# A change to a kernel

A Trainium2 kernel in raw Bass. Each change is traced through the code before it is run; then its result is given, and at the end why.

## The inputs

From the reference program:

~~~python
kernel_name = 'mk_gnn_ffn_d1_gnn_r16_b48b6b'
~~~

The reference program's inputs, by name, type and shape:

~~~text
x: float32 [3125, 256]
src: int32 [53125]
dst: int32 [53125]
edge_attr_256: float32 [53125, 256]
L0_gnn_W_fwd: float32 [256, 1024]
L0_gnn_b_fwd: float32 [256]
L0_gnn_W_back: float32 [256, 1024]
L0_gnn_b_back: float32 [256]
L0_gnn_gamma: float32 [256]
L0_gnn_beta: float32 [256]
L0_ffn_router_w: float32 [32, 256]
L0_ffn_router_b: float32 [32]
L0_ffn_W1: float32 [32, 256, 64]
L0_ffn_b1: float32 [32, 64]
L0_ffn_W2: float32 [32, 64, 256]
L0_ffn_b2: float32 [32, 256]
~~~

## The kernel

This version passes the check below. Parts that the changes do not touch are left out, as marked.

~~~python
import concourse.bass as bass
from concourse import mybir
from contextlib import ExitStack
F32, I32, U16, BF16 = mybir.dt.float32, mybir.dt.int32, mybir.dt.uint16, mybir.dt.bfloat16
ALU = mybir.AluOpType
ACT = mybir.ActivationFunctionType
AX = mybir.AxisListType
P = 128
N, D = 3125, 256
E = 53125
RP, RC = 125, 425
NBLK = (N + P - 1) // P
TAIL = N - (NBLK - 1) * P
UNROLL = 4
TILES = -(-((E + NBLK * (P - 1)) // P) // UNROLL) * UNROLL
GROUPS = TILES // UNROLL
SLOTS = P * TILES
SW = 3 * D + 1
# ... lines 19 to 24 stand in the diff
NONE = -1048576.0
# ... lines 26 to 32 stand in the diff
            return ctx.enter_context(nc.sbuf_tensor(name, [rows, cols], dt))
        def sem(name):
            return ctx.enter_context(nc.semaphore(name))
        def dram(name, shape, dt=F32):
            return nc.dram_tensor(name, shape, dt, kind="Internal").ap()
        h_dram = dram("h_rows", (NBLK * P, D))
        to_dram = dram("to_table", (SLOTS + E, 3), I32)
        from_dram = dram("from_table", (SLOTS, 3), I32)
        xs_dram = dram("rows_by_expert", (FT * P, D))
        ys_dram = dram("outputs_by_expert", (FT * P, D))
        arena = sb("arena", NBLK * SB)
# ... lines 44 to 49 stand in the diff
            v = arena[:, a:a + words]
            return v if dt == F32 else v.bitcast(dt)
        x_sb = carve(NBLK * D)
# ... lines 53 to 58 left out
        ones_r = carve(RC)
        rank = carve(2 * RC)
        pos = carve(RC)
# ... lines 62 to 70 stand in the diff
        step_t = carve(TILES)
# ... lines 72 to 77 stand in the diff
        X = sb("X", 2 * UNROLL * 2 * D)
        PROH = sb("PROH", 2 * 2 * (D + 1) + 2 * 2 * P)
        PR = PROH[:, 0:2 * 2 * (D + 1)]
        OH = PROH[:, 2 * 2 * (D + 1):]
        stage = PROH[:, 0:SB]
        idx = sb("idx", 2 * 2 * 2, I32)
# ... lines 84 to 96 stand in the diff
        t_init = table[:, :]
        w_raw = X[:, 0:2 * 2 * 4 * D]
        Xv = X[:, :].rearrange("p (d u w) -> p d u w", d=2, u=UNROLL)
        PRv = PR.rearrange("p (d u w) -> p d u w", d=2, u=2)
        OHv = OH.rearrange("p (d u w) -> p d u w", d=2, u=2)
        IDv = idx[:, :].rearrange("p (h u f) -> p h u f", h=2, u=2)
        RG = ring[:, :].rearrange("p (u f) -> p u f", u=UNROLL)
# ... lines 104 to 113 stand in the diff
        rw_raw = rows[0:NX, 3 * NX:3 * NX + D]
        lg = rows[:, 400:400 + NX]
        mx8 = rows[:, 440:448]
        mi8 = rows[:, 448:456].bitcast(mybir.dt.uint32)
        eid = rows[:, 460:460 + NBLK]
# ... lines 119 to 122 left out
        tile_e = rows[0:1, 820:820 + 2 * FT]
        tile_ei = rows[0:1, 940:940 + 3 * FT].bitcast(I32)
        M = w_gnn[:, 0:NX * NBLK]
# ... lines 126 to 135 stand in the diff
        meta_id = sem("meta_id")
        v_step = sem("v_step")
        std_ready, var_ready = sem("std_ready"), sem("var_ready")
# ... lines 139 to 150 left out
        from_out, to_out, tables_done = sem("from_out"), sem("to_out"), sem("tables_done")
        disorder_ready, disorder_sum = sem("disorder_ready"), sem("disorder_sum")
        tb_done, td_done, te_done = sem("tb_done"), sem("td_done"), sem("te_done")
        flag_ready = sem("flag_ready")
# ... lines 155 to 162 stand in the diff
        rhs_ready = [[sem(f"rhs_ready_{d}_{u}") for u in range(UNROLL)] for d in range(2)]
        mm_done = [[sem(f"mm_done_{d}_{u}") for u in range(UNROLL)] for d in range(2)]
        summed = [sem(f"summed_{d}") for d in range(2)]
# ... lines 166 to 193 stand in the diff
            for i, k in ((FROM, src), (TO, dst)):
                sp.dma_start(keys[0:RP, i * RC:(i + 1) * RC],
                             k.rearrange("(p c) -> p c", c=RC)).then_inc(keys_in, 16)
# ... lines 197 to 247 left out
            for r, v in ((bf_r, b_fwd), (bb_r, b_back), (ga_r, gamma), (be_r, beta), (rb_r, router_b)):
# ... lines 249 to 255 stand in the diff
                b1_v = b1.rearrange("(a c e) n -> a c e n", a=1, e=2)
                for e in range(2):
# ... lines 258 to 261 left out
                    sp.dma_start(S[0:NH, 0:NX // 2, at_e + 2 * NH:at_e + W_LEN], w2_v[:, :, e, :]).then_inc(ffw_in, 16)
                    sp.dma_start(S[NH:NH + 1, 0:NX // 2, at_e + 2 * NH:at_e + W_LEN],
# ... lines 264 to 287 stand in the diff
        @block.gpsimd
        def _(g):
            g.memset(x_sb.rearrange("p (b d) -> p b d", b=NBLK)[:, NBLK - 1, :], 0.0).then_inc(const_ready, 1)
# ... lines 291 to 332 left out
            def gathers(gather_edges):
                with g.Fori(1, GROUPS + 1) as k1:
                    for u in range(UNROLL):
# ... lines 336 to 348 left out
                        for f, table_rows in ((0, edge), (1, h_dram)):
                            g.indirect_dma_start(
                                out=Xv[:, FROM, u, (1 - f) * D:(2 - f) * D], out_offset=None,
                                in_=table_rows[:, :], in_offset=bass.IndirectOffsetOnAxis(
                                    ap=IDv[:, u // 2, u % 2, f:f + 1], axis=0)).then_inc(got[FROM][u], 16)
            with g.If(sorted_reg == 1):
# ... lines 355 to 360 stand in the diff
                n = P if b < NBLK - 1 else TAIL
# ... lines 362 to 369 stand in the diff
                    g.wait_ge(out_done[b % 4], 16 * (b // 4))
                g.indirect_dma_start(
                    out=yg[0:n, b % 4, :], out_offset=None, in_=ys_dram[:, :],
                    in_offset=bass.IndirectOffsetOnAxis(ap=slot_xi[0:n, b:b + 1], axis=0)).then_inc(y_in[b % 4], 16)
# ... lines 374 to 379 stand in the diff
                a.wait_ge(wt_ready, i + 1)
                a.activation(w_gnn[:, i * 2 * D:(i + 1) * 2 * D], ps[1 + i % 3][:, 0:2 * D], ACT.Copy).then_inc(wt_read, 1)
# ... lines 382 to 387 stand in the diff
                    if u % 2 == 0:
                        for w in (u, u + 1):
                            a.wait_ge(mm_done[FROM][w], k1)
                        a.activation(IDv[:, u // 2], tb[:, bass.ds(k * UNROLL + u, 2), 0:2],
# ... lines 392 to 434 stand in the diff
            def done(ins):
                steps[0] += 1
                ins.then_inc(v_step, 1)
                v.wait_ge(v_step, steps[0])
            for d in range(2):
                v.nop().then_inc(summed[d], 2)
# ... lines 441 to 450 stand in the diff
            cnt = sm(4)
            for d in (FROM, TO):
                kd, bi, li = (t[0:RP, d * RC:(d + 1) * RC] for t in (keys, blk_i, low_i))
# ... lines 454 to 457 left out
                with v.Fori(0, NBLK) as b:
                    v.tensor_scalar(member[0:RP, bass.ds(b * RC, RC)], bh,
                                    iota_f[0:RP, bass.ds(b, 1)], 0.0, ALU.is_equal, ALU.add,
                                    accum_out=cnt[0:RP, bass.ds(b + d * NBLK, 1)]).then_inc(cmp_done[d], 1)
                v.wait_ge(cmp_done[d], NBLK)
# ... lines 463 to 469 stand in the diff
                c25 = slice(d * NBLK, (d + 1) * NBLK)
# ... lines 471 to 566 left out
            v.nop().then_inc(h_ready, 1)
            v.wait_ge(w_in, 32)
            wr = w_raw.rearrange("p (d o i) -> p (d o) i", d=2, o=2)
# ... lines 570 to 582 stand in the diff
                    tile_blk_i[0:1, bass.ds(k * 2 * UNROLL, 2 * UNROLL)], engines=[mybir.EngineType.DVE],
                    min_val=0, max_val=NBLK - 1,
                    skip_runtime_bounds_check_because="a count of at most NBLK - 1 comparisons that hold")
                def operands(u):
                    for d in range(2):
                        if u >= 2:
                            v.wait_ge(mm_done[d][u - 2], k1 + 1)
                        else:
                            v.wait_ge(mm_done[d][u + 2], k1)
                        if d == TO:
                            v.wait_ge(key_ready[u], k1)
# ... lines 594 to 603 stand in the diff
                        else:
# ... lines 605 to 620 left out
            v.nop().then_inc(loop_done, 1)
            v.wait_ge(rows_in, 16 * 6)
# ... lines 623 to 693 stand in the diff
            eb = eid.rearrange("p (a b) -> p a b", a=1).broadcast_to([P, NX, NBLK])
            done(v.tensor_tensor(Mv, ib, eb, ALU.is_equal))
# ... lines 696 to 743 left out
            done(v.tensor_copy(tp[:, :, 1], te))
# ... lines 745 to 767 stand in the diff
                for u in range(UNROLL):
# ... lines 769 to 778 stand in the diff
                pe.wait_ge(cmp_done[d], NBLK)
                nc.tensor.matmul(tot_ps[d], ones_m[0:RP, :], cnt[0:RP, d * NBLK:(d + 1) * NBLK], start=True, stop=True)
# ... lines 781 to 787 left out
            for i in range(6):
                if i >= 3:
                    pe.wait_ge(wt_read, i - 2)
                for j in range(2):
                    d, kk = (2 * i + j) // 6, (2 * i + j) % 6
                    col = kk * P if kk < 4 else (kk + 2) * P
                    for o in range(2):
                        last = nc.tensor.transpose(ps[1 + i % 3][:, (2 * j + o) * P:(2 * j + o + 1) * P],
# ... lines 796 to 798 left out
            with pe.Fori(1, GROUPS + 1) as k1:
# ... lines 800 to 806 stand in the diff
                        nc.tensor.matmul(acc[:, 512:SW], OHv[:, d, u % 2, :], PRv[:, d, u % 2, :], start=True,
                                         stop=True).then_inc(mm_done[d][u], 1)
            pe.wait_ge(loop_done, 1)
            pe.wait_ge(rows_in, 16 * 6)
            for kk in range(2):
                last = nc.tensor.transpose(ps[3][:, 512 + kk * NX:512 + (kk + 1) * NX],
# ... lines 813 to 845 stand in the diff
                nc.tensor.matmul(ps[0][:, i * 512:i * 512 + half], before[:, :], M[:, i * half:(i + 1) * half],
                                 start=True, stop=True)
                last = nc.tensor.matmul(ps[1][:, i * 512:i * 512 + half], ones_m[:, :], M[:, i * half:(i + 1) * half],
                                        start=True, stop=True)
            last.then_inc(ranks_ready, 1)
# ... lines 851 to 888 stand in the diff
# ... lines 889 to 903 left out
~~~

## The check

Each version is built for the chip and then run in the instruction-level simulator with its race detector on. The run must end, and the outputs must be finite and agree with the reference within bounds. A version can fail by a data race, a semaphore race, a deadlock, NaN or inf, wrong values, a read of memory that it has not written, or a refusal by the build. The simulator fills memory that was never written with NaN and refuses most reads of bytes that still belong to an earlier tile. The race detector takes semaphore waits and drains, with what follows from them, as order. Queue order serves between TensorE's matmuls and transposes, except in the row-tile case below; on another engine it does not order a compute instruction's write after an earlier compute instruction's read, whatever the distance. It also counts as data races, when nothing orders them, two engines on one PSUM bank and 32-partition quadrant, reads included; two matmuls from different row tiles of one tiling mode into one bank and quadrant; and two Pool instructions in which different Q7 cores both read or both write the same 16 partitions, the cores being counted from each operand's start partition. A wait on an engine's compute instruction covers its earlier compute instructions. Most reads of SBUF or PSUM bytes last written under another tensor's name are refused, padding included.

## Change 1, to the kernel above

~~~diff
--- before.py
+++ after.py
@@ -19,6 +19,7 @@
 SB = 2 * SW
 NX, NH, SLOPE, EPS = 32, 64, 0.01, 1e-5
 FT = (N + NX * (P - 1)) // P
+ES = 4
 W_AT = 2 * D
 W_LEN = 2 * NH + D
 B1_AT = W_AT + 2 * W_LEN
@@ -26,7 +27,7 @@
 TO, FROM = 0, 1
 def gnn_ffn(nc, x, src, dst, edge, w_fwd, b_fwd, w_back, b_back, gamma, beta,
             router_w, router_b, w1, b1, w2, b2, out):
-    assert RP * RC == E and FT % 2 == 0 and B1_AT + 2 * NH <= SB and NX // 2 <= NBLK
+    assert RP * RC == E and FT % ES == 0 and B1_AT + 2 * NH <= SB and NX // 2 <= NBLK
     ctx = ExitStack()
     with ctx:
         def sb(name, cols, dt=F32, rows=P):
@@ -44,6 +45,7 @@
         at = [0]
         def carve(cols, dt=F32):
             words = cols if dt in (F32, I32) else (cols + 1) // 2
+            assert at[0] + words <= NBLK * SB
             a = at[0]
             at[0] = a + words
             assert at[0] <= NBLK * SB
@@ -62,9 +64,7 @@
         pos_i = carve(RC, I32)
         row_i = carve(RC, I32)
         col_i = carve(RC, I32)
-        slot_id = carve(2 * RC, I32)
         member = carve(NBLK * RC, U16)
-        meta = carve(2 * RC * 3, I32)
         to_init = carve(TILES * 3, I32)
         tile_n = carve(TILES)
         tile_b = carve(2 * TILES)
@@ -72,6 +72,9 @@
         delta_t = carve(TILES)
         rows_f = carve(2 * TILES)
         sorted_f = carve(4)
+        at[0] = SCATTERED = NBLK * SB - 2 * RC * 4
+        slot_id = carve(2 * RC, I32)
+        meta = carve(2 * RC * 3, I32)
         S = arena[:, :].rearrange("p (b w) -> p b w", b=NBLK)
         w_gnn = sb("w_gnn", 2 * 6 * D)
         table = sb("table", TILES * 3, I32)
@@ -84,13 +87,14 @@
         ring = sb("ring", UNROLL * 3, I32)
         late = sb("late", UNROLL)
         key_to = sb("key_to", UNROLL)
+        dist = sb("dist", 2 * P)
         first_e = sb("first_e", TILES)
         neg_blk = sb("neg_blk", TILES)
         iota_f = sb("iota_f", P)
         ident = sb("ident", P)
         before = sb("before", P)
         ones_m = sb("ones_m", P)
-        small = sb("small", 18 * 2 * NBLK)
+        small = sb("small", 18 * 2 * NBLK + 1)
         tile_blk_i = sb("tile_blk_i", 2 * TILES, I32, 1)
         tile_rows_i = sb("tile_rows_i", 2 * TILES, I32, 1)
         flag_i = sb("flag_i", 1, I32, 1)
@@ -104,10 +108,10 @@
         def sm(i, cols=2 * NBLK, dt=F32):
             v = small[:, i * 2 * NBLK:i * 2 * NBLK + cols]
             return v if dt == F32 else v.bitcast(dt)
+        eps_c = small[:, 18 * 2 * NBLK:]
         ST = X[:, 0:2 * 6 * P].rearrange("p (d k n) -> p d k n", d=2, k=6)
         free = X[:, 2 * 6 * P:]
-        v_a, v_h, xin, xn_c, xT = (free[:, i * D:(i + 1) * D] for i in range(5))
-        bf_r, bb_r, ga_r, be_r = (free[:, (5 + i) * D:(6 + i) * D] for i in range(4))
+        v_a, bf_r, bb_r, ga_r, be_r, xn_c, xT = (free[:, i * D:(i + 1) * D] for i in range(7))
         rows = table[:, :].bitcast(F32)
         rb_r = rows[:, 0:NX]
         rwT = rows[:, NX:3 * NX]
@@ -126,10 +130,10 @@
         R1 = w_gnn[:, NX * NBLK:2 * NX * NBLK]
         R2 = w_gnn[:, 2 * NX * NBLK:3 * NX * NBLK]
         R3 = w_gnn[0:1, 0:FT * (NX - 1)]
-        xt2, xT2, y2 = (X[:, i * 2 * D:(i + 1) * 2 * D].rearrange("p (s w) -> p s w", s=2) for i in range(3))
-        h2 = X[:, 6 * D:6 * D + 2 * NH].rearrange("p (s w) -> p s w", s=2)
-        hT2 = X[:, 7 * D:7 * D + 2 * P].rearrange("p (s w) -> p s w", s=2)
-        yg = X[:, 8 * D:12 * D].rearrange("p (s w) -> p s w", s=4)
+        xt2, xT2, y2 = (X[:, i * ES * D:(i + 1) * ES * D].rearrange("p (s w) -> p s w", s=ES) for i in range(3))
+        h2 = X[:, 12 * D:12 * D + ES * NH].rearrange("p (s w) -> p s w", s=ES)
+        hT2 = X[:, 13 * D:13 * D + ES * P].rearrange("p (s w) -> p s w", s=ES)
+        yg = xT2
         ps = [ctx.enter_context(nc.psum_tensor(f"ps{i}", [P, 1024], F32)) for i in range(4)]
         x_in, keys_in, next_in, w_in = sem("x_in"), sem("keys_in"), sem("next_in"), sem("w_in")
         const_ready = sem("const_ready")
@@ -155,8 +159,9 @@
         table_in = sem("table_in")
         wsum_ready, wt_ready, wt_read = sem("wsum_ready"), sem("wt_ready"), sem("wt_read")
         meta_in = [sem(f"meta_in{u}") for u in range(UNROLL)]
-        late_done = [sem(f"late_done{u}") for u in range(UNROLL)]
+        late_done = sem("late_done")
         key_ready = [sem(f"key_ready{u}") for u in range(UNROLL)]
+        dist_ready, oh_ready = sem("dist_ready"), sem("oh_ready")
         idx_ready = [sem(f"idx_ready{h}") for h in range(2)]
         edges_in = [sem(f"edges_in{u}") for u in range(UNROLL)]
         got = [[sem(f"got_{d}_{u}") for u in range(UNROLL)] for d in range(2)]
@@ -166,28 +171,33 @@
         loop_done = sem("loop_done")
         rows_in = sem("rows_in")
         staged, sT_ready, st_copied = sem("staged"), [sem(f"sT_ready{d}") for d in range(2)], [sem(f"st_copied{d}") for d in range(2)]
-        agg_ready, agg_read, hx_in = sem("agg_ready"), sem("agg_read"), sem("hx_in")
+        agg_ready, agg_read, hx_in, xb_ready = sem("agg_ready"), sem("agg_read"), sem("hx_in"), sem("xb_ready")
         rwT_ready, rwT_copied = sem("rwT_ready"), sem("rwT_copied")
-        a_step, block_done, x1_done = sem("a_step"), sem("block_done"), sem("x1_done")
-        res_done, x1_stat, lg_done, mx_done = sem("res_done"), sem("x1_stat"), sem("lg_done"), sem("mx_done")
+        block_done, x1_done, lg_done, mx_done = sem("block_done"), sem("x1_done"), sem("lg_done"), sem("mx_done")
+        msg_done = [sem(f"msg_done{i}") for i in range(4)]
+        r_sum, r_stat, r_std, r_rstd = sem("r_sum"), sem("r_stat"), sem("r_std"), sem("r_rstd")
+        scaled, x1_sum, x1_stat, x1_std, x1_rstd = (
+            sem(n) for n in ("scaled", "x1_sum", "x1_stat", "x1_std", "x1_rstd"))
         xn_staged, xT_ready, xT_copied, logits_ready = sem("xn_staged"), sem("xT_ready"), sem("xT_copied"), sem("logits_ready")
         picked, r_step = sem("picked"), sem("r_step")
         ffw_in = sem("ffw_in")
         onehot_ready, ranks_ready = sem("onehot_ready"), sem("ranks_ready")
         slots_x_ready, xs_out = sem("slots_x_ready"), sem("xs_out")
-        xt_in = [sem(f"xt_in{s}") for s in range(2)]
+        xt_in = [sem(f"xt_in{s}") for s in range(ES)]
         f_xT, f_xTc, f_h, f_hc, f_hT, f_hTc, f_o, f_oc = (
-            [sem(f"{n}{s}") for s in range(2)]
-            for n in ("f_xT", "f_xTc", "f_h", "f_hc", "f_hT", "f_hTc", "f_o", "f_oc"))
-        ys_out = [sem(f"ys_out{s}") for s in range(2)]
+            sem(n) for n in ("f_xT", "f_xTc", "f_h", "f_hc", "f_hT", "f_hTc", "f_o", "f_oc"))
+        ys_out = [sem(f"ys_out{s}") for s in range(ES)]
         tiles_known = sem("tiles_known")
         ones_row = sem("ones_row")
         y_in = [sem(f"y_in{s}") for s in range(4)]
-        out_ready = [sem(f"out_ready{s}") for s in range(4)]
+        out_ready = sem("out_ready")
         out_done = [sem(f"out_done{s}") for s in range(4)]
         tot_ps = [ps[d][:, 0:NBLK] for d in range(2)]
         base_ps = [ps[d][:, 512:512 + NBLK] for d in range(2)]
         dis_ps = ps[2][:, 512:513]
+        DEPTH = 6
+        def has(i, lag):
+            return not isinstance(i, int) or 0 <= i - lag < NBLK
         block = ctx.enter_context(nc.Block())
         @block.sync
         def _(sp):
@@ -249,7 +259,7 @@
                 sp.dma_start(r, v.rearrange("(a n) -> a n", a=1).broadcast_to([P, v.shape[0]])).then_inc(rows_in, 16)
             sp.dma_start(rw_raw, router_w[:, :]).then_inc(rows_in, 16)
             def weights():
-                sp.wait_ge(block_done, NX // 2)
+                sp.wait_ge(x1_done, NX // 2)
                 w1_v = w1.rearrange("(c e) (k p) h -> p c e k h", e=2, p=P)
                 w2_v = w2.rearrange("(c e) h n -> h c e n", e=2)
                 b2_v = b2.rearrange("(a c e) n -> a c e n", a=1, e=2)
@@ -264,24 +274,27 @@
                                  b2_v[:, :, e, :]).then_inc(ffw_in, 16)
                     sp.dma_start(S[0:1, 0:NX // 2, B1_AT + e * NH:B1_AT + (e + 1) * NH],
                                  b1_v[:, :, e, :]).then_inc(ffw_in, 16)
-            with sp.Fori(1, NBLK) as b1_:
+            def rows_of(b1_):
                 b = b1_ - 1
-                sp.wait_ge(x1_done, b1_)
-                sp.dma_start(v_h, h_dram[bass.ds(b * P, P), :]).then_inc(hx_in, 16)
-                sp.dma_start(xin, x[bass.ds(b * P, P), :]).then_inc(hx_in, 16)
-            sp.wait_ge(x1_done, NBLK)
-            sp.dma_start(v_h, h_dram[(NBLK - 1) * P:NBLK * P, :]).then_inc(hx_in, 16)
-            sp.dma_start(xin[0:TAIL, :], x[(NBLK - 1) * P:N, :]).then_inc(hx_in, 16)
+                n = TAIL if isinstance(b, int) else P
+                sp.wait_ge(xb_ready, b1_)
+                sp.wait_ge(staged, b1_)
+                sp.dma_start(arena[:, bass.ds(b * SB + D, D)], h_dram[bass.ds(b * P, P), :]).then_inc(hx_in, 16)
+                sp.dma_start(arena[0:n, bass.ds(b * SB + 2 * D, D)], x[bass.ds(b * P, n), :]).then_inc(hx_in, 16)
+            with sp.Fori(1, NX // 2 + 5) as b1_:
+                rows_of(b1_)
             weights()
+            with sp.Fori(NX // 2 + 5, NBLK) as b1_:
+                rows_of(b1_)
+            rows_of(NBLK)
             sp.wait_ge(xs_out, 16 * NBLK)
-            with sp.Fori(1, FT // 2 + 1) as k1:
-                k = k1 - 1
-                for s in range(2):
-                    sp.wait_ge(f_xT[s], k1)
-                    sp.dma_start(xt2[:, s, :], xs_dram[bass.ds((2 * k + s) * P, P), :]).then_inc(xt_in[s], 16)
+            with sp.Fori(0, FT // ES) as k:
+                for s in range(ES):
+                    sp.wait_ge(f_xT, ES * k + s + 1)
+                    sp.dma_start(xt2[:, s, :], xs_dram[bass.ds((ES * k + s) * P, P), :]).then_inc(xt_in[s], 16)
             for b in range(NBLK):
                 n = P if b < NBLK - 1 else TAIL
-                sp.wait_ge(out_ready[b % 4], b // 4 + 1)
+                sp.wait_ge(out_ready, b + 1)
                 sp.dma_start(out[b * P:b * P + n, :], yg[0:n, b % 4, :]).then_inc(out_done[b % 4], 16)
             for s in range(4):
                 sp.wait_ge(out_done[s], 16 * len(range(s, NBLK, 4)))
@@ -355,6 +368,13 @@
                 gathers(False)
             with g.If(sorted_reg == 0):
                 gathers(True)
+            g.wait_ge(rows_in, 16 * 6)
+            g.nop().then_inc(xb_ready, 1)
+            with g.Fori(1, NBLK + 1) as b1_:
+                b = b1_ - 1
+                xb = arena[:, bass.ds(b * SB + 2 * D, D)]
+                g.wait_ge(hx_in, 32 * b1_)
+                g.tensor_tensor(xb, xb, be_r, ALU.add).then_inc(xb_ready, 1)
             g.wait_ge(xs_init, 16 * (D // P))
             g.wait_ge(slots_x_ready, 1)
             for b in range(NBLK):
@@ -362,8 +382,8 @@
                 g.indirect_dma_start(
                     out=xs_dram[:, :], out_offset=bass.IndirectOffsetOnAxis(ap=slot_xi[0:n, b:b + 1], axis=0),
                     in_=S[0:n, b, D:2 * D], in_offset=None).then_inc(xs_out, 16)
-            for s in range(2):
-                g.wait_ge(ys_out[s], 16 * (FT // 2))
+            for s in range(ES):
+                g.wait_ge(ys_out[s], 16 * (FT // ES))
             for b in range(NBLK):
                 n = P if b < NBLK - 1 else TAIL
                 if b >= 4:
@@ -374,6 +394,7 @@
         @block.scalar
         def _(a):
             a.nop().then_inc(st_copied[0], 1)
+            a.nop().then_inc(xT_copied, 1)
             a.wait_ge(var_ready, 1)
             a.activation(sm(1, NBLK), sm(0, NBLK), ACT.Sqrt).then_inc(std_ready, 1)
             for i in range(6):
@@ -382,6 +403,7 @@
             tb = table[:, :].rearrange("p (t f) -> p t f", f=3)
             a.wait_ge(table_in, 16)
             a.wait_ge(flag_ready, 1)
+            tbf = table[:, :].bitcast(F32)
             with a.Fori(1, GROUPS + 1) as k1:
                 k = k1 - 1
                 for u in range(UNROLL):
@@ -392,43 +414,74 @@
                                      ACT.Copy).then_inc(idx_ready[u // 2], 1)
                     a.wait_ge(meta_in[u], 16 * k1)
                     a.activation(late[:, u:u + 1], RG[:, u, 0:1], ACT.Relu, scale=-1.0,
-                                 bias=first_e[:, bass.ds(k * UNROLL + u, 1)]).then_inc(late_done[u], 1)
-                    a.wait_ge(late_done[u], k1)
+                                 bias=first_e[:, bass.ds(k * UNROLL + u, 1)]).then_inc(late_done, 1)
+                    a.wait_ge(late_done, k * UNROLL + u + 1)
                     a.activation(key_to[:, u:u + 1], late[:, u:u + 1], ACT.Identity, scale=-4096.0,
                                  bias=RG[:, u, 2:3].bitcast(F32)).then_inc(key_ready[u], 1)
+                for u in range(UNROLL):
+                    if u >= 2:
+                        a.wait_ge(mm_done[FROM][u - 2], k1 + 1)
+                    else:
+                        a.wait_ge(mm_done[FROM][u + 2], k1)
+                    a.activation(dist[:, (u % 2) * P:(u % 2 + 1) * P], iota_f[:, :], ACT.Square,
+                                 bias=tbf[:, bass.ds((k * UNROLL + u) * 3 + 2, 1)]).then_inc(dist_ready, 1)
+                    a.wait_ge(dist_ready, k * UNROLL + u + 1)
+                    a.activation(OHv[:, FROM, u % 2, :], dist[:, (u % 2) * P:(u % 2 + 1) * P], ACT.Relu, scale=-1.0,
+                                 bias=ones_m[:, 0:1]).then_inc(oh_ready, 1)
             a.wait_ge(loop_done, 1)
-            with a.Fori(1, NBLK + 1) as b1_:
-                b = b1_ - 1
-                a.wait_ge(sT_ready[1], b1_)
-                a.activation(stage, arena[:, bass.ds(b * SB, SB)], ACT.Copy).then_inc(staged, 1)
-                a.wait_ge(sT_ready[0], b1_ + 1)
-                a.wait_ge(agg_ready, b1_)
-                a.activation(ST[:, 0], ps[0][:, 0:6 * P].rearrange("p (k n) -> p k n", k=6),
-                             ACT.Copy).then_inc(st_copied[0], 1)
-                for i in range(2):
-                    a.wait_ge(var_ready, 2 * b + i + 2)
-                    a.activation(sm(3, 1), sm(2, 1), ACT.Sqrt).then_inc(std_ready, 1)
-                a.wait_ge(block_done, b1_)
-                a.wait_ge(xT_ready, b1_)
-                a.activation(xn_c, arena[:, bass.ds(b * SB + D, D)], ACT.Copy).then_inc(xn_staged, 1)
-                a.wait_ge(xT_ready, b1_ + 1)
-                a.activation(xT, ps[2][:, 512:512 + 2 * P], ACT.Copy).then_inc(xT_copied, 1)
-            def evacuate(k1):
-                for s in range(2):
-                    a.wait_ge(f_xT[s], k1 + 1)
-                    a.activation(xT2[:, s, :], ps[2 * s][:, 0:2 * P], ACT.Copy).then_inc(f_xTc[s], 1)
-                for s in range(2):
-                    a.wait_ge(f_h[s], k1)
-                    a.activation(h2[:, s, :], ps[2 * s][:, 512:512 + NH], ACT.Relu).then_inc(f_hc[s], 1)
-            def store(k1):
-                for s in range(2):
-                    a.wait_ge(f_oc[s], k1 + 1)
-                    a.dma_start(ys_dram[bass.ds(((k1 - 1) * 2 + s) * P, P), :], y2[:, s, :]).then_inc(ys_out[s], 16)
-            evacuate(1)
-            with a.Fori(1, FT // 2) as k1:
-                evacuate(k1 + 1)
-                store(k1)
-            store(FT // 2)
+            def turn(i):
+                if has(i, 0):
+                    b = i
+                    a.wait_ge(sT_ready[1], b + 1)
+                    a.activation(stage, arena[:, bass.ds(b * SB, SB)], ACT.Copy).then_inc(staged, 1)
+                if has(i, 3):
+                    b = i - 3
+                    a.wait_ge(x1_stat, b + 1)
+                    a.activation(sm(2, 1), sm(12, 2)[:, 1:2], ACT.Sqrt, bias=eps_c).then_inc(x1_std, 1)
+                if has(i, 2):
+                    b = i - 2
+                    a.wait_ge(r_stat, b + 1)
+                    a.activation(sm(0, 1), sm(13, 2)[:, 1:2], ACT.Sqrt, bias=eps_c).then_inc(r_std, 1)
+                if has(i, 0):
+                    b = i
+                    a.wait_ge(sT_ready[0], b + 2)
+                    a.activation(ST[:, 0], ps[0][:, 0:6 * P].rearrange("p (k n) -> p k n", k=6),
+                                 ACT.Copy).then_inc(st_copied[0], 1)
+                if has(i, 5):
+                    b = i - 5
+                    a.wait_ge(xT_ready, b + 2)
+                    a.wait_ge(logits_ready, b + 1)
+                    a.activation(xT, ps[2][:, 512:512 + 2 * P], ACT.Copy).then_inc(xT_copied, 1)
+                if has(i, 4):
+                    b = i - 4
+                    a.wait_ge(block_done, b + 1)
+                    a.wait_ge(xT_ready, b + 1)
+                    a.activation(xn_c, arena[:, bass.ds(b * SB + D, D)], ACT.Copy).then_inc(xn_staged, 1)
+            for i in range(DEPTH):
+                turn(i)
+            with a.Fori(DEPTH, NBLK) as i:
+                turn(i)
+            for i in range(NBLK, NBLK + DEPTH):
+                turn(i)
+            def rows_back(k):
+                for s in range(ES):
+                    a.wait_ge(f_xT, ES * (k + 1) + s + 1)
+                    a.activation(xT2[:, s, :], ps[s][:, 0:2 * P], ACT.Copy).then_inc(f_xTc, 1)
+            def hidden(k):
+                for s in range(ES):
+                    a.wait_ge(f_h, ES * k + s + 1)
+                    a.activation(h2[:, s, :], ps[s][:, 512:512 + NH], ACT.Relu).then_inc(f_hc, 1)
+            def store(k):
+                for s in range(ES):
+                    a.wait_ge(f_oc, ES * (k + 1) + s + 1)
+                    a.dma_start(ys_dram[bass.ds((ES * k + s) * P, P), :], y2[:, s, :]).then_inc(ys_out[s], 16)
+            rows_back(0)
+            hidden(0)
+            with a.Fori(1, FT // ES) as k:
+                rows_back(k)
+                hidden(k)
+                store(k - 1)
+            store(FT // ES - 1)
         @block.vector
         def _(v):
             steps = [0]
@@ -441,10 +494,9 @@
                 v.nop().then_inc(pick_done[d], 1)
             v.nop().then_inc(st_copied[1], 1)
             v.nop().then_inc(agg_read, 1)
-            v.nop().then_inc(x1_done, 1)
             v.nop().then_inc(picked, 1)
-            for s in range(2):
-                v.nop().then_inc(f_oc[s], 1)
+            v.nop().then_inc(f_oc, ES)
+            done(v.memset(eps_c, EPS))
             v.wait_ge(const_ready, 15)
             mt = meta.rearrange("p (d c f) -> p d c f", d=2, f=3)
             tile_f, tend, off = sm(7), sm(14), sm(15)
@@ -463,7 +515,7 @@
                 done(v.tensor_copy(mt[0:RP, d, :, 1], keys[0:RP, (1 - d) * RC:(2 - d) * RC]))
                 if d == FROM:
                     done(v.tensor_scalar(li, kd, P - 1, None, ALU.bitwise_and))
-                    done(v.tensor_copy(mt[0:RP, d, :, 2].bitcast(F32), li))
+                    done(v.tensor_scalar(mt[0:RP, d, :, 2].bitcast(F32), li, -1.0, None, ALU.mult))
                 else:
                     done(v.tensor_copy(mt[0:RP, d, :, 2].bitcast(F32), kd))
                     v.nop().then_inc(meta_ready, 1)
@@ -570,13 +622,13 @@
             for part in range(2):
                 w = wr[:, :, part * D:(part + 1) * D]
                 v.tensor_tensor(w, w, wr[:, :, 2 * D:3 * D], ALU.add).then_inc(wsum_ready, 1)
-            v.wait_ge(tables_done, 1)
             v.wait_ge(h_out, 16)
             v.wait_ge(init_out, 32)
             v.wait_ge(linear_out, 16)
-            done(v.memset(arena[:, :], 0.0))
+            done(v.memset(arena[:, 0:SCATTERED], 0.0))
+            v.wait_ge(tables_done, 1)
+            done(v.memset(arena[:, SCATTERED:], 0.0))
             v.wait_ge(table_in, 16)
-            tbf = table[:, :].bitcast(F32)
             with v.Fori(1, GROUPS + 1) as k1:
                 k = k1 - 1
                 _, blocks = nc.values_load_multi_w_load_instructions(
@@ -594,10 +646,6 @@
                             v.tensor_scalar(OHv[:, d, u % 2, :], iota_f[:, :], key_to[:, u:u + 1],
                                             neg_blk[:, bass.ds(k * UNROLL + u, 1)],
                                             ALU.subtract, ALU.is_equal).then_inc(rhs_ready[d][u], 1)
-                        else:
-                            v.tensor_scalar(OHv[:, d, u % 2, :], iota_f[:, :],
-                                            tbf[:, bass.ds((k * UNROLL + u) * 3 + 2, 1)], None,
-                                            ALU.is_equal).then_inc(rhs_ready[d][u], 1)
                         if d == TO:
                             v.wait_ge(got[d][u], 16 * k1)
                             v.wait_ge(edges_in[u], 16 * k1)
@@ -623,71 +671,86 @@
             v.wait_ge(rwT_ready, 1)
             done(v.tensor_copy(rwT, ps[3][:, 512:512 + 2 * NX]))
             v.nop().then_inc(rwT_copied, 1)
-            PER = 15
-            def project(b, b1_, b2_):
-                n = [0]
-                def then(ins, own=None):
-                    if own is None:
-                        n[0] += 1
-                        ins.then_inc(a_step, 1)
-                        v.wait_ge(a_step, b * PER + n[0])
-                    else:
-                        ins.then_inc(own, 1)
-                        v.wait_ge(const_ready, 15)
-                        v.wait_ge(own, b2_ if own is x1_done else b1_)
-                v.wait_ge(agg_ready, b1_)
-                v.wait_ge(sT_ready[1], b2_)
-                v.tensor_copy(ST[:, 1], ps[1][:, 0:6 * P].rearrange("p (k n) -> p k n", k=6)).then_inc(st_copied[1], 1)
-                cf = arena[:, bass.ds(b * SB + SW - 1, 1)]
-                cb = arena[:, bass.ds(b * SB + 2 * SW - 1, 1)]
-                x1 = arena[:, bass.ds(b * SB, D)]
-                xn = arena[:, bass.ds(b * SB + D, D)]
-                then(v.tensor_tensor(sm(16, 1), cf, cb, ALU.add))
-                then(v.tensor_scalar(sm(16, 1), sm(16, 1), 1.0, None, ALU.max))
-                then(v.reciprocal(sm(16, 1), sm(16, 1)))
-                v.wait_ge(agg_ready, b2_)
-                then(v.scalar_tensor_tensor(v_a, bf_r, cf, ps[2][:, 0:D], ALU.mult, ALU.add))
-                v.nop().then_inc(agg_read, 1)
-                then(v.scalar_tensor_tensor(v_a, bb_r, cb, v_a, ALU.mult, ALU.add))
-                then(v.tensor_scalar(v_a, v_a, sm(16, 1), None, ALU.mult))
-                then(v.scalar_tensor_tensor(v_a, v_a, SLOPE, v_a, ALU.mult, ALU.max))
-                v.wait_ge(hx_in, 32 * b1_)
-                then(v.tensor_tensor(v_a, v_a, v_h, ALU.add))
-                then(v.bn_stats(sm(17, 6), v_a), res_done)
-                then(v.bn_aggr(sm(17, 12)[:, 8:10], sm(17, 6)))
-                v.tensor_scalar(sm(2, 1), sm(17, 12)[:, 9:10], EPS, None, ALU.add).then_inc(var_ready, 1)
-                v.wait_ge(std_ready, 2 * b + 2)
-                then(v.reciprocal(sm(16, 2)[:, 1:2], sm(3, 1)))
-                then(v.tensor_scalar(v_a, v_a, sm(17, 12)[:, 8:9], sm(16, 2)[:, 1:2], ALU.subtract, ALU.mult))
-                then(v.tensor_tensor(v_a, v_a, ga_r, ALU.mult))
-                then(v.tensor_tensor(v_a, v_a, be_r, ALU.add))
-                then(v.tensor_tensor(x1, v_a, xin, ALU.add), x1_done)
-                then(v.bn_stats(sm(17, 6), x1), x1_stat)
-                then(v.bn_aggr(sm(17, 12)[:, 8:10], sm(17, 6)))
-                v.tensor_scalar(sm(2, 1), sm(17, 12)[:, 9:10], EPS, None, ALU.add).then_inc(var_ready, 1)
-                v.wait_ge(std_ready, 2 * b + 3)
-                then(v.reciprocal(sm(16, 2)[:, 1:2], sm(3, 1)))
-                v.tensor_scalar(xn, x1, sm(17, 12)[:, 8:9], sm(16, 2)[:, 1:2], ALU.subtract,
-                                ALU.mult).then_inc(block_done, 1)
-                assert n[0] == PER
-            def route(b, b1_):
-                v.wait_ge(logits_ready, b1_)
-                v.tensor_tensor(lg, ps[3][:, 0:NX], rb_r, ALU.add).then_inc(lg_done, 1)
-                v.wait_ge(const_ready, 15)
-                v.wait_ge(lg_done, b1_)
-                v.max(mx8, lg).then_inc(mx_done, 1)
-                v.wait_ge(const_ready, 15)
-                v.wait_ge(mx_done, b1_)
-                v.max_index(mi8, mx8, lg).then_inc(r_step, 1)
-                v.wait_ge(r_step, b1_)
-                v.tensor_copy(eid[:, bass.ds(b, 1)], mi8[:, 0:1]).then_inc(picked, 1)
-            project(0, 1, 2)
-            with v.Fori(1, NBLK) as b:
-                b2_ = v.snap(b + 2)
-                b1_ = v.snap(b + 1)
-                project(b, b1_, b2_)
-                route(b - 1, b)
-            route(NBLK - 1, NBLK)
+            rinv = sm(1, NBLK)
+            done(v.tensor_tensor(rinv, S[:, :, SW - 1], S[:, :, 2 * SW - 1], ALU.add))
+            done(v.tensor_scalar(rinv, rinv, 1.0, None, ALU.max))
+            done(v.reciprocal(rinv, rinv))
+            def col(t, c, n=1):
+                return t[:, bass.ds(c, n)]
+            def turn(i):
+                if has(i, 6):
+                    b = i - 6
+                    b1_ = b + 1 if isinstance(b, int) else v.snap(b + 1)
+                    v.wait_ge(picked, b1_)
+                    v.wait_ge(logits_ready, b1_ + 1)
+                    v.tensor_tensor(lg, ps[3][:, 0:NX], rb_r, ALU.add).then_inc(lg_done, 1)
+                    v.wait_ge(const_ready, 15)
+                    v.wait_ge(lg_done, b1_)
+                    v.max(mx8, lg).then_inc(mx_done, 1)
+                    v.wait_ge(const_ready, 15)
+                    v.wait_ge(mx_done, b1_)
+                    v.max_index(mi8, mx8, lg).then_inc(r_step, 1)
+                    v.wait_ge(r_step, b1_)
+                    v.tensor_copy(col(eid, b), mi8[:, 0:1]).then_inc(picked, 1)
+                if has(i, 1):
+                    b = i - 1
+                    v.wait_ge(agg_ready, b + 1)
+                    v.scalar_tensor_tensor(v_a, bf_r, col(arena, b * SB + SW - 1), ps[2][:, 0:D],
+                                           ALU.mult, ALU.add).then_inc(agg_read, 1)
+                if has(i, 0):
+                    v.wait_ge(sT_ready[1], i + 2)
+                    v.tensor_copy(ST[:, 1], ps[1][:, 0:6 * P].rearrange("p (k n) -> p k n", k=6)).then_inc(st_copied[1], 1)
+                if has(i, 3):
+                    b = i - 3
+                    b1_ = b + 1 if isinstance(b, int) else v.snap(b + 1)
+                    v.wait_ge(x1_std, b1_)
+                    v.reciprocal(sm(17, 1), sm(2, 1)).then_inc(x1_rstd, 1)
+                    v.wait_ge(x1_rstd, b1_)
+                    v.tensor_scalar(col(arena, b * SB + D, D), col(arena, b * SB, D), sm(12, 1), sm(17, 1),
+                                    ALU.subtract, ALU.mult).then_inc(block_done, 1)
+                if has(i, 2):
+                    b = i - 2
+                    b1_ = b + 1 if isinstance(b, int) else v.snap(b + 1)
+                    x1 = col(arena, b * SB, D)
+                    v.wait_ge(r_std, b1_)
+                    v.reciprocal(sm(16, 1), sm(0, 1)).then_inc(r_rstd, 1)
+                    v.scalar_tensor_tensor(x1, x1, sm(13, 1), ga_r, ALU.subtract, ALU.mult).then_inc(scaled, 1)
+                    v.wait_ge(r_rstd, b1_)
+                    v.wait_ge(scaled, b1_)
+                    v.scalar_tensor_tensor(x1, x1, sm(16, 1), col(arena, b * SB + 2 * D, D),
+                                           ALU.mult, ALU.add).then_inc(x1_done, 1)
+                    v.wait_ge(const_ready, 15)
+                    v.wait_ge(x1_done, b1_)
+                    v.bn_stats(sm(11, 6), x1).then_inc(x1_sum, 1)
+                    v.wait_ge(const_ready, 15)
+                    v.wait_ge(x1_sum, b1_)
+                    v.bn_aggr(sm(12, 2), sm(11, 6)).then_inc(x1_stat, 1)
+                if has(i, 1):
+                    b = i - 1
+                    b1_ = b + 1 if isinstance(b, int) else v.snap(b + 1)
+                    at_b = b * SB if isinstance(b, int) else v.snap(b * SB)
+                    r = col(arena, at_b, D)
+                    v.wait_ge(agg_read, b + 2)
+                    v.scalar_tensor_tensor(v_a, bb_r, col(arena, at_b + 2 * SW - 1), v_a,
+                                           ALU.mult, ALU.add).then_inc(msg_done[1], 1)
+                    v.wait_ge(msg_done[1], b1_)
+                    v.scalar_tensor_tensor(v_a, v_a, SLOPE, v_a, ALU.mult, ALU.max).then_inc(msg_done[2], 1)
+                    v.wait_ge(xb_ready, b + 2)
+                    v.wait_ge(msg_done[2], b1_)
+                    v.scalar_tensor_tensor(r, v_a, col(rinv, b), col(arena, at_b + D, D),
+                                           ALU.mult, ALU.add).then_inc(msg_done[3], 1)
+                    v.wait_ge(const_ready, 15)
+                    v.wait_ge(msg_done[3], b1_)
+                    v.bn_stats(sm(10, 6), r).then_inc(r_sum, 1)
+                    v.wait_ge(const_ready, 15)
+                    v.wait_ge(r_sum, b1_)
+                    v.bn_aggr(sm(13, 2), sm(10, 6)).then_inc(r_stat, 1)
+            for i in range(DEPTH):
+                turn(i)
+            with v.Fori(DEPTH, NBLK) as i:
+                turn(i)
+            for i in range(NBLK, NBLK + DEPTH + 1):
+                turn(i)
             v.wait_ge(picked, NBLK + 1)
             Mv = M.rearrange("p (e b) -> p e b", e=NX)
             ib = iota_f[:, 0:NX].rearrange("p (e a) -> p e a", a=1).broadcast_to([P, NX, NBLK])
@@ -745,23 +808,23 @@
             v.nop().then_inc(tiles_known, 1)
             done(v.memset(hT2[NH:NH + 1, :, :], 1.0))
             v.nop().then_inc(ones_row, 1)
-            def expert_tiles(k1):
-                for s in range(2):
-                    v.wait_ge(f_hT[s], k1)
-                    v.tensor_copy(hT2[0:NH, s, :], ps[2 * s + 1][0:NH, 0:P]).then_inc(f_hTc[s], 1)
-                for s in range(2):
-                    v.wait_ge(f_o[s], k1)
-                    if not isinstance(k1, int):
-                        v.wait_ge(ys_out[s], 16 * (k1 - 1))
-                    v.tensor_scalar(y2[:, s, :], ps[2 * s + 1][:, 512:512 + D], 0.0, None, ALU.max).then_inc(f_oc[s], 1)
-            expert_tiles(1)
-            with v.Fori(2, FT // 2 + 1) as k1:
-                expert_tiles(k1)
+            def expert_tiles(k):
+                for s in range(ES):
+                    v.wait_ge(f_hT, ES * k + s + 1)
+                    v.tensor_copy(hT2[0:NH, s, :], ps[s][0:NH, 2 * P:3 * P]).then_inc(f_hTc, 1)
+                for s in range(ES):
+                    v.wait_ge(f_o, ES * k + s + 1)
+                    if not isinstance(k, int):
+                        v.wait_ge(ys_out[s], 16 * k)
+                    v.tensor_scalar(y2[:, s, :], ps[s][:, 512 + NH:512 + NH + D], 0.0, None, ALU.max).then_inc(f_oc, 1)
+            expert_tiles(0)
+            with v.Fori(1, FT // ES) as k:
+                expert_tiles(k)
             for b in range(NBLK):
                 n = P if b < NBLK - 1 else TAIL
                 v.wait_ge(y_in[b % 4], 16 * (b // 4 + 1))
                 y = yg[0:n, b % 4, :]
-                v.tensor_tensor(y, y, S[0:n, b, 0:D], ALU.add).then_inc(out_ready[b % 4], 1)
+                v.tensor_tensor(y, y, S[0:n, b, 0:D], ALU.add).then_inc(out_ready, 1)
         @block.tensor
         def _(pe):
             for d in range(2):
@@ -769,10 +832,9 @@
                     pe.nop().then_inc(mm_done[d][u], 1)
             pe.nop().then_inc(sT_ready[0], 1)
             pe.nop().then_inc(sT_ready[1], 1)
-            pe.nop().then_inc(agg_ready, 1)
+            pe.nop().then_inc(logits_ready, 1)
             pe.nop().then_inc(xT_ready, 1)
-            for s in range(2):
-                pe.nop().then_inc(f_xT[s], 1)
+            pe.nop().then_inc(f_xT, ES)
             cnt = sm(4)
             pe.wait_ge(const_ready, 15)
             for d in (FROM, TO):
@@ -800,7 +862,11 @@
                 k = k1 - 1
                 for u in range(UNROLL):
                     for d in range(2):
-                        pe.wait_ge(rhs_ready[d][u], 2 * k1)
+                        if d == TO:
+                            pe.wait_ge(rhs_ready[d][u], 2 * k1)
+                        else:
+                            pe.wait_ge(rhs_ready[d][u], k1)
+                            pe.wait_ge(oh_ready, k * UNROLL + u + 1)
                         pe.wait_ge(summed[d], k * UNROLL + u + 1)
                         acc = ps[2 * d + u % 2]
                         nc.tensor.matmul(acc[:, 0:512], OHv[:, d, u % 2, :], Xv[:, d, u, :], start=True, stop=True)
@@ -813,33 +879,52 @@
                                            rw_raw[:, kk * P:(kk + 1) * P], ident[0:NX, 0:NX])
             last.then_inc(rwT_ready, 1)
             pe.wait_ge(rwT_copied, 1)
-            with pe.Fori(1, NBLK + 1) as b1_:
-                pe.wait_ge(staged, b1_)
-                for d in range(2):
-                    pe.wait_ge(st_copied[d], b1_)
-                    for kk in range(6):
-                        last = nc.tensor.transpose(ps[d][:, kk * P:(kk + 1) * P],
-                                                   stage[:, d * SW + kk * P:d * SW + (kk + 1) * P], ident[:, :])
-                    last.then_inc(sT_ready[d], 1)
-                pe.wait_ge(agg_read, b1_)
-                for d in range(2):
-                    pe.wait_ge(st_copied[d], b1_ + 1)
-                    for kk in range(6):
-                        last = nc.tensor.matmul(ps[2][:, 0:D], ST[:, d, kk, :],
-                                                w_gnn[:, (d * 6 + kk) * D:(d * 6 + kk + 1) * D],
-                                                start=(d == 0 and kk == 0), stop=(d == 1 and kk == 5))
-                last.then_inc(agg_ready, 1)
-                pe.wait_ge(xn_staged, b1_)
-                for kk in range(2):
-                    last = nc.tensor.transpose(ps[2][:, 512 + kk * P:512 + (kk + 1) * P],
-                                               xn_c[:, kk * P:(kk + 1) * P], ident[:, :])
-                last.then_inc(xT_ready, 1)
-                pe.wait_ge(xT_copied, b1_)
-                pe.wait_ge(picked, b1_)
-                for kk in range(2):
-                    last = nc.tensor.matmul(ps[3][:, 0:NX], xT[:, kk * P:(kk + 1) * P],
-                                            rwT[:, kk * NX:(kk + 1) * NX], start=(kk == 0), stop=(kk == 1))
-                last.then_inc(logits_ready, 1)
+            def transposes(d, b):
+                pe.wait_ge(st_copied[d], b + 1)
+                for kk in range(6):
+                    last = nc.tensor.transpose(ps[d][:, kk * P:(kk + 1) * P],
+                                               stage[:, d * SW + kk * P:d * SW + (kk + 1) * P], ident[:, :])
+                last.then_inc(sT_ready[d], 1)
+            def products(d, b):
+                pe.wait_ge(st_copied[d], b + 2)
+                for kk in range(6):
+                    last = nc.tensor.matmul(ps[2][:, 0:D], ST[:, d, kk, :],
+                                            w_gnn[:, (d * 6 + kk) * D:(d * 6 + kk + 1) * D],
+                                            start=(d == 0 and kk == 0), stop=(d == 1 and kk == 5))
+                return last
+            def turn(i):
+                if has(i, 1):
+                    pe.wait_ge(agg_read, i)
+                    products(0, i - 1)
+                if has(i, 0):
+                    pe.wait_ge(staged, i + 1)
+                    transposes(0, i)
+                if has(i, 1):
+                    products(1, i - 1).then_inc(agg_ready, 1)
+                if has(i, 0):
+                    transposes(1, i)
+                if has(i, 4):
+                    b = i - 4
+                    pe.wait_ge(xn_staged, b + 1)
+                    pe.wait_ge(xT_copied, b + 1)
+                    for kk in range(2):
+                        last = nc.tensor.transpose(ps[2][:, 512 + kk * P:512 + (kk + 1) * P],
+                                                   xn_c[:, kk * P:(kk + 1) * P], ident[:, :])
+                    last.then_inc(xT_ready, 1)
+                if has(i, 5):
+                    b = i - 5
+                    pe.wait_ge(xT_copied, b + 2)
+                    pe.wait_ge(picked, b + 1)
+                    for kk in range(2):
+                        last = nc.tensor.matmul(ps[3][:, 0:NX], xT[:, kk * P:(kk + 1) * P],
+                                                rwT[:, kk * NX:(kk + 1) * NX], start=(kk == 0), stop=(kk == 1))
+                    last.then_inc(logits_ready, 1)
+            for i in range(DEPTH):
+                turn(i)
+            with pe.Fori(DEPTH, NBLK) as i:
+                turn(i)
+            for i in range(NBLK, NBLK + DEPTH):
+                turn(i)
             pe.wait_ge(onehot_ready, 1)
             half = NX * NBLK // 2
             for i in range(2):
@@ -851,38 +936,45 @@
             pe.wait_ge(tiles_known, 1)
             pe.wait_ge(ones_row, 1)
             pe.wait_ge(ffw_in, 16 * 10)
-            with pe.Fori(1, FT // 2 + 1) as k1:
-                k = k1 - 1
+            def rows_T(k):
+                for s in range(ES):
+                    pe.wait_ge(xt_in[s], 16 * k + 16)
+                    for kk in range(2):
+                        last = nc.tensor.transpose(ps[s][:, kk * P:(kk + 1) * P],
+                                                   xt2[:, s, kk * P:(kk + 1) * P], ident[:, :])
+                    last.then_inc(f_xT, 1)
+            def layers(k, more):
                 _, at_ = nc.values_load_multi_w_load_instructions(
-                    tile_ei[0:1, bass.ds(k * 4, 4)], engines=[mybir.EngineType.PE],
+                    tile_ei[0:1, bass.ds(k * 2 * ES, 2 * ES)], engines=[mybir.EngineType.PE],
                     min_val=0, max_val=(NX // 2 - 1) * SB + W_LEN,
                     skip_runtime_bounds_check_because="a count of at most NX - 1 comparisons, scaled")
-                for s in range(2):
-                    pe.wait_ge(xt_in[s], 16 * k1)
-                    for kk in range(2):
-                        last = nc.tensor.transpose(ps[2 * s][:, kk * P:(kk + 1) * P],
-                                                   xt2[:, s, kk * P:(kk + 1) * P], ident[:, :])
-                    last.then_inc(f_xT[s], 1)
-                for s in range(2):
-                    pe.wait_ge(f_xTc[s], k1)
-                    h = ps[2 * s][:, 512:512 + NH]
+                for s in range(ES):
+                    pe.wait_ge(f_xTc, ES * k + s + 1)
+                    h = ps[s][:, 512:512 + NH]
                     nc.tensor.matmul(h, ones_m[0:1, :], arena[0:1, bass.ds(at_[2 * s + 1] + B1_AT, NH)],
                                      start=True, stop=False)
                     for kk in range(2):
                         last = nc.tensor.matmul(h, xT2[:, s, kk * P:(kk + 1) * P],
                                                 arena[:, bass.ds(at_[2 * s] + W_AT + kk * NH, NH)],
                                                 start=False, stop=(kk == 1))
-                    last.then_inc(f_h[s], 1)
-                for s in range(2):
+                    last.then_inc(f_h, 1)
+                for s in range(ES):
+                    copied = ES * k + s + 1 if isinstance(k, int) else pe.snap(ES * k + s + 1)
                     pe.wait_ge(const_ready, 15)
-                    pe.wait_ge(f_hc[s], k1)
-                    nc.tensor.transpose(ps[2 * s + 1][0:NH, 0:P], h2[:, s, :], ident[:, :]).then_inc(f_hT[s], 1)
-                for s in range(2):
-                    pe.wait_ge(f_hTc[s], k1)
-                    pe.wait_ge(f_oc[s], k1)
-                    nc.tensor.matmul(ps[2 * s + 1][:, 512:512 + D], hT2[0:NH + 1, s, :],
+                    pe.wait_ge(f_hc, copied)
+                    nc.tensor.transpose(ps[s][0:NH, 2 * P:3 * P], h2[:, s, :], ident[:, :]).then_inc(f_hT, 1)
+                if more:
+                    rows_T(k + 1)
+                for s in range(ES):
+                    pe.wait_ge(f_hTc, ES * k + s + 1)
+                    pe.wait_ge(f_oc, ES * k + s + 1)
+                    nc.tensor.matmul(ps[s][:, 512 + NH:512 + NH + D], hT2[0:NH + 1, s, :],
                                      arena[0:NH + 1, bass.ds(at_[2 * s] + W_AT + 2 * NH, D)],
-                                     start=True, stop=True).then_inc(f_o[s], 1)
+                                     start=True, stop=True).then_inc(f_o, 1)
+            rows_T(0)
+            with pe.Fori(0, FT // ES - 1) as k:
+                layers(k, True)
+            layers(FT // ES - 1, False)
 _INS = ['x', 'src', 'dst', 'edge_attr_256', 'L0_gnn_W_fwd', 'L0_gnn_b_fwd', 'L0_gnn_W_back', 'L0_gnn_b_back',
         'L0_gnn_gamma', 'L0_gnn_beta', 'L0_ffn_router_w', 'L0_ffn_router_b', 'L0_ffn_W1', 'L0_ffn_b1',
         'L0_ffn_W2', 'L0_ffn_b2']
~~~

### Trace

1. Hunks in order.
- `ES = 4`; assert `FT % ES == 0`; an extra assert in `carve`.
- `slot_id`, `meta` move to the arena tail at `SCATTERED`.
- New `dist` (2·P), `small` +1 column, `eps_c`.
- `free` re-cut into 7 pieces; `xt2/xT2/y2/h2/hT2` get 4 slots; `yg = xT2`.
- Semaphores: `late_done`, `f_*`, `out_ready` become single; new `dist_ready`, `oh_ready`, `xb_ready`, `r_*`, `x1_*`.
- SP: h and x rows load into arena columns `b*SB+D` and `b*SB+2D`; `weights()` after 20 blocks.
- Pool: adds `be_r` to the x rows.
- ACT: builds the FROM one-hot; pipelined `turn`; 4-slot expert stage.
- DVE: negated `li`, split memset, pipelined `turn`.
- PE: waits on `oh_ready`; pipelined `turn`; `rows_T`/`layers` on `ps[s]`.

2. Constants. NBLK=25, TAIL=53, SW=769, SB=1538, FT=7189//128=56; recomputed, 3125+32·127=7189 and 56·128=7168, so FT=56 and 56%4=0. TILES: (53125+3175)//128=439, rounded to 440; GROUPS=110. `SCATTERED`=38450−3400=35050; the tail holds 850+2550=3400 words. X is 4096 columns; `hT2` ends at 13·256+512=3840; `free` needs 1536+1792=3328. Both fit.

3. SBUF. The arena is 153,800 B, X 16,384, `w_gnn` 12,288, PROH 6,160, `table` 5,280, the rest about 13 KB with `dist`. The total is near 207,000 B, against about 208 KiB=212,992; growth is 1,028 B. Semaphore count changes by a few. No refusal follows from these figures.

4. One-hot on ACT. `Square(iota + (−li))`, then `Relu(1 − dist)`, gives 1 at equality and 0 for integer distance ≥1. Padding with `NONE` squares to about 1.1e12, finite, giving 0. Is the `dist` slot rewritten before the earlier Relu read it? For u=2, `mm_done[FROM][0] >= k1+1` covers the matmul of u=0, which waited on `oh_ready >= k*4+1`, the Relu itself. For u=0, `mm_done[FROM][2] >= k1` is the prior group's u=2. That closes both `dist` and `OHv`. `rhs_ready[FROM][u]` now gets one increment a trip and PE waits `k1`; the remaining increment is in omitted lines.

5. Cycle in the edge loop? ACT's first u-loop waits on `mm_done[FROM][w] >= k1` (previous group) and `meta_in`; its second loop needs matmuls u=0,1 of this group, which need `key_ready[0..1]` and `idx_ready`, already issued. The refill of `meta_in` is in omitted lines.

6. `hx_in`, two DMAs a block. Block b1_ is issued after `xb_ready >= b1_`, which is Pool's add for block b1_−2 zero-based plus the nop: value 2 follows the add of block 0, which waited `hx_in >= 32`. Only one pair is in flight, so the count is unambiguous. The loads wait `staged >= b1_`, so the ACT copy has read the block. The count columns 768 and 1537 lie outside 256..767. Tail rows 53..127 of block 24 keep finite sums.

7. `stage` and `ST`. ACT `stage` write for b waits `sT_ready[1] >= b+1`, which is transposes(1,b−1), covering earlier PE work. `ST[:,0]` write for b waits `sT_ready[0] >= b+2`, transposes(0,b), issued after products(0,b−1): covered. `ST[:,1]` waits transposes(1,i), after products(1,i−1): covered. `ps[2]` bank 0: products(0,i−1) waits `agg_read >= i`, the DVE read of block i−2; the DVE read of b waits `agg_ready >= b+1`. The transposes between the two halves of the group go to `ps[0]`, another bank, so written-bits survive.

8. DVE statistics, same-engine reuse.
- `v_a` write in turn i after the read by `msg_done[3]` in turn i−1: waited in that turn.
- `sm(12,1)` is read by the `block_done` instruction (b=i−3) and rewritten by `bn_aggr` later in the same turn. No wait on `block_done`, but `wait_ge(r_rstd)` is on a later DVE instruction and covers it. ACT's read of `sm(12)[1]` is covered by `x1_std >= b1_`.
- `sm(13)` is read by `scaled` (waited) and by ACT (`r_std` waited) before the rewrite.
- `sm(2,1)` rewritten by ACT for b after `x1_stat >= b+1`; that `bn_aggr` is in DVE turn b+2, after the reciprocal of block b−1 and `wait_ge(x1_rstd)` in that turn. Closed.
- `sm(0,1)` for b after `r_stat >= b+1` (DVE turn b+1), which follows `wait_ge(r_rstd)` for b−1. Closed.
- `rinv = sm(1)` spans columns 50..74, apart from these.

9. The `xn` write over the h rows at `b*SB+D` follows their read by `msg_done[3]`, waited two turns earlier. The DMA write is chained through `hx_in` and `xb_ready >= b+2`.

10. Router chain. `xn_c` write for b waits `xT_ready >= b+1`, the transposes of b−1. PE transposes of b wait `xT_copied >= b+1`, the copy of b−1 out of `ps[2]` bank 1. The `xT` write waits `logits_ready >= b+1`, logits of b−1. Logits of b wait `picked >= b+1`. Deadlock test at i=10: ACT copies xT(5), needing PE turn 9 for both waits; then `xn_c`(6), needing `block_done` from DVE turn 9. DVE turn 10 needs logits(4) from PE turn 9 and `agg_ready` for block 9 from PE turn 10, which needs `st_copied[1]` from DVE turn 9 and `staged` from the head of ACT turn 10. ACT turn 10 needs `x1_stat`, `r_stat` from DVE turn 9. No cycle. DVE's last turn is 30, giving b=24.

11. `weights()` writes columns 512..1407 of blocks 0..15 (W_LEN=384, B1_AT=1280, end 1408). It waits `x1_done >= 16`; with the initial nop removed, that is block 15's read of columns 512..767, and it covers the earlier DVE read of column 768. SP has issued 20 blocks before, so DVE can reach 16; block 17 of turn 17's neighbours is already loaded. Columns 0..511 stay untouched.

12. Expert stage, PSUM. `ps[s]` bank 0 holds rows (0..255) and hT (256..383); bank 1 holds h (512..575) and out (576..831). Sharing is new.
- hT transpose, tile (k,s), bank 0: waits `f_hc`, an ACT instruction after `rows_back(k)`; the ACT read of bank 0 is covered. The DVE read of hT(k−1,s) was waited through `f_hTc` in layers(k−1).
- `rows_T(k+1)` writes `ps[s][:, 0:256]`, bank 0, all four quadrants, right after the hT transposes. Its only wait is `xt_in[s] >= 16*k+16`. DVE meanwhile, released by `f_hT >= 4k+s+1`, runs `tensor_copy(hT2[0:NH, s, :], ps[s][0:NH, 2*P:3*P])`, bank 0, quadrants 0–1. `pe.wait_ge(f_hTc, …)` comes only after `rows_T`. Does `xt_in` carry DVE order? At k=0, SP's load of tile 4+s waits `f_xT >= 4+s+1`, produced by `rows_T(0)` on PE alone. Nothing links it to `f_hTc`. PE write and DVE read of `ps[0]` bank 0 are unordered in the first trip. The Trainium skill, "PSUM — Partial Sum Buffer", states that disjoint columns of one bank and quadrant still collide.

13. Remaining places. The h matmul of k+1 writes bank 1 after waiting only `f_xTc`, while DVE reads out(k,s) in that bank until `f_oc`: a second unordered pair of the same kind. ACT `rows_back(k+1)` reading bank 0 is likewise unordered against the DVE hT read. `f_oc` counts match: initial 4, store(k) waits 4(k+1)+s+1. `yg = xT2` is overwritten after all `ys_out`, which follow all matmuls.

14. Weighing. The earlier phases close on printed waits. The first fault is the bank conflict of step 12, unordered on every schedule at k=0; those of step 13 come later. The forecast is a data race on PSUM.

Verdict before the run: it fails with a data race (chance of passing: 4 in 100).

### Result

The version failed with a data race.

~~~text
PsumBankConflict: PSUM bank conflict (core 0): PE WRITE(ps0) and the earlier DVE READ(ps0) both use PSUM bank 0, partitions 0-31, and nothing orders them: the earlier instruction is DVE instruction #3119 and engine PE is only synchronized with DVE instructions through #3118.
Prior Instruction I-4767 : DVE TensorCopy wait:S[f_hT]>=1 out=[dt.float32@X_set+3328:[[4096, 64], [1, 128]]] in=[dt.float32@ps0_set+256:[[1024, 64], [1, 128]]]  update:S[f_hTc]++1
Current Instruction I-5435 :  PE Matmult wait:S[xt_in0]>=R[PE_tmp_5432] out=[dt.float32@ps0_set:[[1024, 128], [1, 128]]] in=[dt.float32@ident_set:[[128, 128], [1, 128]], dt.float32@X_set:[[4096, 128], [1, 128]]] start_tensor_calc=True stop_tensor_calc=True is_transpose=True tile_size=(128, 128) tile_position=(0, 0) 
~~~

## Trying a fix

Step 12 found it: the PE write is `rows_T(1)` into `ps0` bank 0, gated by `xt_in0` alone; DVE #3119 is the first `f_hT` copy. `f_hTc` must precede `rows_T`. Step 13's bank 1 pair needs `f_oc` before the h matmul; that also orders ACT's h read after DVE's.

~~~diff
--- before.py
+++ after.py
@@ -950,4 +950,5 @@
                     skip_runtime_bounds_check_because="a count of at most NX - 1 comparisons, scaled")
                 for s in range(ES):
+                    pe.wait_ge(f_oc, ES * k + s + 1)
                     pe.wait_ge(f_xTc, ES * k + s + 1)
                     h = ps[s][:, 512:512 + NH]
@@ -965,4 +966,5 @@
                     nc.tensor.transpose(ps[s][0:NH, 2 * P:3 * P], h2[:, s, :], ident[:, :]).then_inc(f_hT, 1)
                 if more:
+                    pe.wait_ge(f_hTc, ES * k + ES)
                     rows_T(k + 1)
                 for s in range(ES):
~~~

Count `4k+4` covers all four hT copies, and ACT's next bank 0 reads follow through `f_xT`. `f_oc >= 4k+s+1`, with the initial four, covers the output read of trip k−1. No cycle appears: those copies need only `f_hT` and the previous trip's outputs, whose stores follow `hidden(k-1)`. The remaining risk is a fault in later trips or the final gathers, which the stopped run never reached. Chance of passing: 85 in 100.

The patched version passed the check.

The run confirms the two waits together in the simulator; it was not run on a chip. They cure the bank 0 race and close step 13's pairs, though no run tested the `f_oc` hunk alone. The change's layout stays. `ES * k + ES` gives slots 0 to 2 more order than needed: each waits for all four copies. The later `f_oc` wait is now redundant, and the printed lines show no further place to mend.

## Why change 1 failed

Two engines on one bank and 32-partition quadrant must be ordered, disjoint columns included. That is the checker's rule, and the Trainium skill, "PSUM — Partial Sum Buffer", agrees: such overlaps raise status 1004 and readers mostly get wrong data, so a chip's result is at risk when the accesses overlap in time. Before the change, `ps[2 * s]` and `ps[2 * s + 1]` kept these regions in different banks, and the next trip's row transposes followed this trip's `f_hTc` waits.

The trace in hindsight. The forecast was right, and step 12 decided it. Its `16*k+16` is the count for `rows_T(k)`; for `rows_T(k + 1)` the count is `16*k+32`, which leaves its conclusion as it is. Step 3 is false: "the rest about 13 KB" is 17,352 B from the printed `sb` calls, so "near 207,000 B" is 211,264 B, about 1,500 B below the limit of about 212,800 B; the run shows that the build accepted it. Steps 4 and 5 rested on left-out lines (the remaining `rhs_ready` increment, the `meta_in` refill); the run reached the expert stage, which settles both for the simulator. Step 10 is wrong that "DVE's last turn is 30": `range(NBLK, NBLK + DEPTH + 1)` ends at 31, a turn in which every `has` is false; 30 is the last turn with work, and it does give b=24. Both pairs of step 13 are ordered in the patched version: the h matmul through `f_oc`, and ACT's read in `rows_back(k+1)` through `f_hTc` and then `f_xT`.

To carry over. When a change packs several PSUM results into one tensor and hoists the next trip's TensorE writes ahead of this trip's waits, map each region to its 512-column bank. Check that each hoisted write, and each read that it releases, is ordered against the other engines' accesses to that bank and quadrant, reads included, and not only to its own columns.
